# A change to a kernel

A Trainium2 kernel in raw Bass. Each change is traced through the code before it is run; then its result is given, and at the end why.

## The inputs

The reference program's inputs, by name, type and shape:

~~~text
x: float32 [8, 128, 128]
cond_1024: float32 [8, 128]
fside_Bx1x1024x16_0: float32 [8, 1, 128, 16]
L0_cond_router_W: float32 [256, 8]
L0_cond_router_bias: float32 [8]
L0_cond_w1: float32 [128, 256]
L0_cond_w3: float32 [128, 256]
L0_cond_w2: float32 [256, 128]
L0_cond_W1e: float32 [8, 128, 128]
L0_cond_W2e: float32 [8, 128, 128]
L0_ffn_router_w: float32 [8, 128]
L0_ffn_w1: float32 [128, 1536]
L0_ffn_w2: float32 [1536, 128]
L1_cond_W_z: float32 [128, 128]
L1_cond_U_z: float32 [128, 128]
L1_cond_C_z: float32 [128, 128]
L1_cond_b_z: float32 [128]
L1_cond_W_r: float32 [128, 128]
L1_cond_U_r: float32 [128, 128]
L1_cond_C_r: float32 [128, 128]
L1_cond_b_r: float32 [128]
L1_cond_W: float32 [128, 128]
L1_cond_U: float32 [128, 128]
L1_cond_C: float32 [128, 128]
L1_cond_b: float32 [128]
L1_ffn_W1: float32 [8, 128, 512]
L1_ffn_b1: float32 [8, 512]
L1_ffn_W2: float32 [8, 512, 128]
L1_ffn_b2: float32 [8, 128]
L1_ffn_gate_w: float32 [128, 8]
L1_ffn_gate_b: float32 [8]
L1_ffn_temperature: float32 []
L2_cond_W: float32 [128, 128]
L2_cond_fc_bias: float32 [128]
L2_ffn_gate_w: float32 [128, 8]
L2_ffn_gate_b: float32 [8]
L2_ffn_w1: float32 [8, 128, 512]
L2_ffn_b1: float32 [8, 512]
L2_ffn_w2: float32 [8, 512, 128]
L2_ffn_b2: float32 [8, 128]
L3_cond_Wx: float32 [128, 128]
L3_cond_Wh: float32 [128, 128]
L3_cond_b: float32 [128]
L3_ffn_P_w: float32 [64, 128]
L3_ffn_U1: float32 [12, 64]
L3_ffn_U2: float32 [12, 64]
L3_ffn_U3: float32 [12, 64]
L3_ffn_W1: float32 [12, 512, 128]
L3_ffn_W2: float32 [12, 128, 512]
L3_ffn_b2: float32 [12, 128]
~~~

## The kernel

This version passes the check below. Parts that the changes do not touch are left out, as marked.

~~~python
from contextlib import ExitStack
import concourse.bass as bass
from concourse import mybir
F32 = mybir.dt.float32
F32R = mybir.dt.float32r
ALU = mybir.AluOpType
ACT = mybir.ActivationFunctionType
AX = mybir.AxisListType
P = 128
B, T, D = 8, 128, 128
CT = 32
CHUNKS = T // CT
N = CT * B
TILES = N // P
E = 8
E3 = 12
NR3 = 3
F = 512
# ... lines 19 to 23 left out
L0_EARLY = "C0 C1 C2 C3 F0 F1 F2 F3 F4 F5 C4 C5".split()
L0_LATE = "C0 C1 C2 C3 C4 C5 F0 F1 F2 F3 F4 F5".split()
# ... lines 26 to 30 left out
HOLD = 4
MID_SLOT = 7
REST_C = 4
GRU_SLOT = L0_UNITS.index(("F", 5, 0)) + 5
def layer_units(stream, k, first=0, last=LU):
    return [(stream, i, k) for i in range(first, last)]
UNITS = L0_UNITS[:-HOLD] + layer_units("A", 0) + L0_UNITS[-HOLD:]
UNITS += layer_units("B", 0, 0, LU - HOLD)
for k in range(1, CHUNKS):
    UNITS += layer_units("A", k) + layer_units("B", k - 1, LU - HOLD)
    UNITS += layer_units("B", k, 0, LU - HOLD if k < CHUNKS - 1 else LU)
SLOTS = len(UNITS) + 2
AT = {u: n for n, u in enumerate(UNITS)}
A_START = AT["A", 0, 0]
C3 = AT["A", 0, CHUNKS - 1]
SIG_SLOT = [AT["C", 5, k] + 5 for k in range(CHUNKS)]
SIG_SLOT[2] = AT["C", 5, CHUNKS - 1] + 1
SIG_LATE = SIG_SLOT[1]
GELU_AGAIN = AT["F", 5, 1], A_START - 2
UP_HI_SLOTS = [8, 9] + [14 + e for e in range(E - 2)], [A_START + 4 + 2 * e for e in range(E)]
W1_SLOTS = [AT[stream, i, k] for k in (1, 2) for stream, i in zip("AAABBB", (7, 9, 11, 7, 9, 11))]
def unit(n):
    return UNITS[n] if 0 <= n < len(UNITS) else ("", 0, 0)
def fills_y(u):
    return u[0] in "CF" and u[:2] != ("C", 0) or u[0] in "AB" and u[1] % 2 == 1
DOWNS = [n for n, u in enumerate(UNITS) if fills_y(u)]
def gru_steps(n):
    if n >= A_START:
        return [n - A_START + CT] if n - A_START < (CHUNKS - 1) * CT else []
    return []
def beat(n, quarter):
    g = 4 * (n - GRU_SLOT) + quarter
    if not GRU_SLOT <= n < A_START or g // 3 >= CT or g % 3 == 2:
        return None, None
    return (g // 3, None) if g % 3 == 0 else (None, g // 3)
def rnn_steps(n):
    return [2 * (n - C3), 2 * (n - C3) + 1] if C3 <= n < C3 + CT else []
# ... lines 68 to 74 stand in the diff
def x_mid(n):
    names = [(name, unit(n - lag)[2]) for name, lag, place in (
        ("c", 4, ("C", 5)), ("f", 4, ("F", 5)), ("logits", 5, ("C", 5)), ("sum0", 3, ("A", LU - 1)),
        ("sum1", 3, ("B", LU - 1))) if unit(n - lag)[:2] == place]
    return names
def x_late(n):
    names = [("mid", m) for m in range(3) if n == MID_SLOT + m // 2]
    names += [("zp", unit(n - 3)[2])] if unit(n - 3)[:2] == ("A", LU - 1) else []
    names += [(name, 0) for name, slot in (("addr", L3_ADDR), ("score", L3_SCORE)) if slot == n]
    return names
X = []
for n in range(SLOTS):
    X += x_early(n) + x_mid(n) + x_late(n)
X += [("sum1", CHUNKS - 1)]
M_PRO, M_L3 = 2, 3
Y_L3 = 2 * E3 // 4
def m_of(*name):
    return M_PRO + X.index(name)
U0_L3 = len(UNITS)
Y0_L3 = len(DOWNS)
M0_L3 = M_PRO + len(X)
def routed(l, k):
    return 2 * k + l + 1 + ((l, k) == (1, CHUNKS - 1))
def at(start, n):
    return slice(start, start + n)
def made_by_act(n):
    return sum(stream in "FAB" or stream == "C" and i > 1 for stream, i, c in UNITS[:n + 1])
class OwnOrder:
    def __init__(self, engine, sem):
        self.engine, self.sem, self.n = engine, sem, 0
    def __call__(self, instruction):
        instruction.then_inc(self.sem, 1)
        self.n += 1
        self.engine.wait_ge(self.sem, self.n)
def adaln_ffn_program(nc, a, out):
    with ExitStack() as ctx:
        def sb(name, shape, dtype=F32, scope=ctx):
            return scope.enter_context(nc.sbuf_tensor(name, shape, dtype))
# ... lines 113 to 116 left out
        def sem(name):
            return ctx.enter_context(nc.semaphore(name))
# ... lines 119 to 179 left out
        with ExitStack() as layers:
            with ExitStack() as raw:
                l1_up_raw = sb("l1_up_raw", [P, E, F], scope=raw)
# ... lines 183 to 218 left out
        weighted = gated[:, 2:4, :]
        R3 = [sb(name + "_3", [P, NG]) for name in "score sig_a sig_b rank mask gap".split()]
        R3 += [sb(name + "_3", [P, E]) for name in ("top", "den")]
        score = sb("score", [P, NG])
        sig_a = sb("sig_a", [P, NG])
        sig_b = sb("sig_b", [P, NG])
        cmp_a = sb("cmp_a", [P, TILES * E * E])
        cmp_b = sb("cmp_b", [P, TILES * E * E])
        rank = sb("rank", [P, NG])
        mask = sb("mask", [P, NG])
        gap = sb("gap", [P, NG])
        table = sb("table", [P, 1])
        comb = sb("comb", [P, NG])
        comb_x = sb("comb_x", [P, T * B // P * E])
        mix_l = [sb(f"comb_l{l}", [P, TILES, 32]) for l in (1, 2)]
        comb_turned = sb("comb_turned", [P, TILES, 32])
        group_mask = sb("group_mask", [P, P // 32])
        comb_b = sb("comb_b", [P, TILES * E])
        comb_f = [comb_b, sb("comb_odd", [P, TILES * E])]
        mix2 = sb("mix2", [P, TILES, E3])
        top = sb("top", [P, E])
        den = sb("den", [P, E])
        okay = sb("okay", [P, E])
        R12 = [score, sig_a, sig_b, rank, mask, gap, top, den]
        combT_a = sb("combT_a", [P, N])
        combT_b = sb("combT_b", [P, N])
        pair_w = sb("pair_w", [P, 4 * D], F32R)
        dw1 = nc.dram_tensor("dw1", (CHUNKS, E3, N), F32, kind="Internal").ap()
        U = [psum("U0"), psum("U1")]
        Y = [psum("Y0"), psum("Y1")]
        M = [psum("M0"), psum("M1")]
        ZR = psum("ZR")
        HH = psum("HH")
        ident_made, consts = sem("ident_made"), sem("consts")
        ld_first, ld_l0f = sem("ld_first"), sem("ld_l0f")
        ld_x, ld_small, ld_l0, ld_late = sem("ld_x"), sem("ld_small"), sem("ld_l0"), sem("ld_late")
        ld_w13, ld_bias, third_ready = sem("ld_w13"), sem("ld_bias"), sem("third_ready")
        ld_l1, ld_l2, ld_w1, ld_w2 = sem("ld_l1"), sem("ld_l2"), sem("ld_w1"), [sem(f"ld_w2_{third}") for third in range(E3 // 4)]
        u_full = sem("u_full")
        x_turned, x_first, x_rest = sem("x_turned"), sem("x_first"), sem("x_rest")
        y_full, y_free = sem("y_full"), sem("y_free")
        m_full, m_free = sem("m_full"), sem("m_free")
        e_full, ga_full, gd_full = sem("e_full"), sem("ga_full"), sem("gd_full")
        l3_hid = sem("l3_hid")
        set_up = sem("set_up")
        l0_sig, silu_done = sem("l0_sig"), sem("silu_done")
        gru_zr, gru_gates, gru_rh = sem("gru_zr"), sem("gru_gates"), sem("gru_rh")
        gru_hh, gru_cand, gru_h, gru_keep = sem("gru_hh"), sem("gru_cand"), sem("gru_h"), sem("gru_keep")
        l1_split, z_scaled, pre_full, l2_gelu = sem("l1_split"), sem("z_scaled"), sem("pre_full"), sem("l2_gelu")
        up_hi, up_split = sem("up_hi"), (sem("l1_up_split"), sem("l2_up_split"))
        pair_ready, gru_scaled = sem("pair_ready"), sem("gru_scaled")
        w1_turned, w1_hi, w1_split, w2_hi = sem("w1_turned"), sem("w1_hi"), sem("w1_split"), sem("w2_hi")
        w2_turned, w2_split = sem("w2_turned"), sem("w2_split")
        zeros, scaled_odd = sem("zeros"), sem("scaled_odd")
        soft_gap, soft_tanh, comb_ready = sem("soft_gap"), sem("soft_tanh"), sem("comb_ready")
        combT_ready = sem("combT_ready")
        dw_stored, dw_loaded, weighted_full = sem("dw_stored"), sem("dw_loaded"), sem("weighted_full")
        scaled_hi, scaled_all = sem("scaled_hi"), sem("scaled_all")
        l3_hid_hi, l3_hid_all = sem("l3_hid_hi"), sem("l3_hid_all")
        relu_done = sem("relu_done")
        rnn_pre, rnn_h = sem("rnn_pre"), sem("rnn_h")
        l3_consts, l3_ready, out_done = sem("l3_consts"), sem("l3_ready"), sem("out_done")
        dve_own, pool_own = sem("dve_own"), sem("pool_own")
        W13_LOADS, L0_LOADS, L0F_LOADS, L12_LOADS, W1_LOADS, W2_LOADS = 2, 3, 2, 2, 4, 4
        first_loads = [
            (cond[:, :], a["cond_1024"]),
            (rows[:, 0:E], a["L0_cond_router_bias"].unsqueeze(0)),
            (rows[:, E:2 * E], a["L1_ffn_gate_b"].unsqueeze(0)),
            (rows[:, 2 * E:3 * E], a["L2_ffn_gate_b"].unsqueeze(0)),
            (rows[:, 3 * E:], a["L1_ffn_temperature"].unsqueeze(0)),
            (l0_rw[:, :, :], a["L0_cond_router_W"].rearrange("(h d) e -> d h e", h=2)),
            (l0f_rw_in[:, :], a["L0_ffn_router_w"]),
        ]
        small_loads = [
            (gru_c[:, 0:D], a["L1_cond_C_z"]),
            (gru_c[:, D:2 * D], a["L1_cond_C_r"]),
            (gru_c[:, 2 * D:], a["L1_cond_C"]),
            (cond_pair[0:B, :], a["cond_1024"]),
            (cond_pair[32:40, :], a["cond_1024"]),
            (pair_bias[:, 0:D], a["L1_cond_b_z"].unsqueeze(0).to_broadcast([40, D])),
            (pair_bias[:, D:2 * D], a["L1_cond_b_r"].unsqueeze(0).to_broadcast([40, D])),
            (pair_bias[:, 2 * D:3 * D], a["L1_cond_b"].unsqueeze(0).to_broadcast([40, D])),
            (pair_bias[:, 3 * D:], a["L2_cond_fc_bias"].unsqueeze(0).to_broadcast([40, D])),
            (l2_v[:, :].rearrange("i (b r) -> i b r", b=B), a["fside_Bx1x1024x16_0"].rearrange("b o i r -> (o i) b r")),
            (l2_w_in[:, :], a["L2_cond_W"]),
            (b1_in[0:E * Q, :], a["L1_ffn_b1"].rearrange("e (q p) -> (e q) p", p=P)),
            (b1_in[E * Q:, :], a["L2_ffn_b1"].rearrange("e (q p) -> (e q) p", p=P)),
            (l3_p_in[:, :], a["L3_ffn_P_w"]),
        ]
        address_loads = [
            (l3_u_in[0:E3, :], a["L3_ffn_U1"]),
            (l3_u_in[E3:2 * E3, :], a["L3_ffn_U2"]),
            (l3_u_in[2 * E3:, :], a["L3_ffn_U3"]),
        ]
        late_loads = [(gru_w[:, g, :], a["L1_cond_W" + suffix]) for g, suffix in enumerate(("_z", "_r", ""))]
        late_loads += [(gru_u[:, g, :], a["L1_cond_U" + suffix]) for g, suffix in enumerate(("_z", "_r", ""))]
        late_loads += [
            (gate_w[:, 0, :], a["L1_ffn_gate_w"]),
            (gate_w[:, 1, :], a["L2_ffn_gate_w"]),
            (rnn_b[:, :], a["L3_cond_b"].unsqueeze(1)),
            (rnn_w[:, 0, :], a["L3_cond_Wx"]),
            (rnn_w[:, 1, :], a["L3_cond_Wh"]),
        ]
        bias_loads = [(b2[l][at(32 * b, E), :], a[f"L{l + 1}_ffn_b2"]) for l in range(2) for b in range(P // 32)]
        bias_loads += [(l3_b2[at(32 * b, E3), :], a["L3_ffn_b2"]) for b in range(P // 32)]
        FIRST, SMALL, LATE = len(first_loads), len(small_loads) + len(address_loads), len(late_loads)
        def low_of(j):
            return (scaled_all, POOL_FIRST.index(j) + 1) if j in POOL_FIRST else (scaled_odd, (j - 1) // 2)
        def bank_of(*name):
            return M[m_of(*name) % 2]
        block = ctx.enter_context(nc.Block())
        @block.sync
        def _(sp):
            sp.dma_start(x_in, a["x"].rearrange("b t d -> t b d")).then_inc(ld_x, 16)
            sp.dma_start(l0_w13[:, 0, :], a["L0_cond_w1"]).then_inc(ld_w13, 16)
            sp.dma_start(l0_w13[:, 1, :], a["L0_cond_w3"]).then_inc(ld_w13, 16)
            for dst, src in first_loads:
                sp.dma_start(dst, src).then_inc(ld_first, 16)
            sp.dma_start(l0_up[:, :, :], a["L0_cond_W1e"].rearrange("e c h -> c e h")).then_inc(ld_l0, 16)
            sp.dma_start(l0_w2[:, :, :], a["L0_cond_w2"].rearrange("(q p) d -> p q d", p=P)).then_inc(ld_l0, 16)
            sp.dma_start(l0_dn[:, :, :], a["L0_cond_W2e"].rearrange("e h c -> h e c")).then_inc(ld_l0, 16)
            sp.dma_start(l0f_up[:, :], a["L0_ffn_w1"]).then_inc(ld_l0f, 16)
            sp.dma_start(l0f_dn[:, :, :], a["L0_ffn_w2"].rearrange("(q p) d -> p q d", p=P)).then_inc(ld_l0f, 16)
            for dst, src in address_loads:
                sp.dma_start(dst, src).then_inc(ld_small, 16)
            sp.dma_start(l1_up_raw[:, :, :], a["L1_ffn_W1"].rearrange("e d f -> d e f")).then_inc(ld_l1, 16)
            sp.wait_ge(zeros, 4)
            for dst, src in late_loads:
                sp.dma_start(dst, src).then_inc(ld_late, 16)
            sp.dma_start(l1_dn[:, :, :, :], a["L1_ffn_W2"].rearrange("e (q p) d -> p e q d", p=P)).then_inc(ld_l1, 16)
            sp.dma_start(l2_up_raw[:, :, :], a["L2_ffn_w1"].rearrange("e d f -> d e f")).then_inc(ld_l2, 16)
            sp.dma_start(l2_dn[:, :, :, :], a["L2_ffn_w2"].rearrange("e (q p) d -> p e q d", p=P)).then_inc(ld_l2, 16)
            for b in range(W1_LOADS):
                sp.dma_start(stage[at(b * 32, 32), :].rearrange("p (j d) -> p j d", d=32),
                             a["L3_ffn_W1"].rearrange("e (j p) d -> p (e j) d", p=32)[:, :, at(b * 32, 32)]).then_inc(ld_w1, 16)
            for dst, src in bias_loads:
                sp.dma_start(dst, src).then_inc(ld_bias, 16)
            sp.wait_ge(u_full, AT["A", LU - 1, CHUNKS - 1] + 1)
            for third in range(E3 // 4):
                for b in range(W2_LOADS):
                    sp.dma_start(w2_raw[at(b * 32, 32), at(third * 4, 4), :, :, :].rearrange("p e j q h -> p (e j) (q h)"),
                                 a["L3_ffn_W2"].rearrange("e (j o) h -> o (e j) h", o=32)
                                 [:, at(third * 16, 16), at(b * P, P)]).then_inc(ld_w2[third], 16)
            def spread_weights(c):
                sp.wait_ge(comb_ready, 2 * CHUNKS + c + (c > 0))
                for b in range(P // 32):
                    sp.dma_start(dw1[c, :, :].rearrange("e (i b t) -> e i b t", i=TILES, t=32)[:, :, b, :],
                                 turned[at(b * 32, E3), :, :]).then_inc(dw_stored, 16)
                sp.wait_ge(dw_stored, 16 * (P // 32) * (c + 1))
                if c:
                    sp.wait_ge(weighted_full, c * (E3 // 2))
                else:
                    sp.wait_ge(u_full, AT["B", 0, CHUNKS - 1] + 1)
                sp.dma_start(l3_bc[:, :, :].rearrange("p e n -> p (e n)"),
                             dw1[c, :, :].rearrange("e n -> (e n)").unsqueeze(0).to_broadcast([P, N * E3])).then_inc(dw_loaded, 16)
            spread_weights(0)
            for c in range(CHUNKS):
                if c < CHUNKS - 1:
                    spread_weights(c + 1)
                for i in range(TILES):
                    sp.wait_ge(y_free, Y0_L3 + c * Y_L3 + (i + 1) * E3 // 4)
                    for b in range(P // CT):
                        sp.dma_start(out[i * (P // CT) + b, c * CT:(c + 1) * CT, :],
                                     acc_a[b * CT:(b + 1) * CT, i, :]).then_inc(out_done, 16)
            sp.wait_ge(out_done, CHUNKS * B * 16)
        @block.gpsimd
        def _(pool):
# ... lines 386 to 402 left out
            own(pool.affine_select(out=pair, in_=pair, compare_op=ALU.not_equal, fill=1.0,
                                   base=0, pattern=[[0, CT], [-1, B]], channel_multiplier=1))
            own(pool.affine_select(out=pair, in_=pair, compare_op=ALU.not_equal, fill=1.0,
                                   base=-32, pattern=[[0, CT], [-1, B]], channel_multiplier=1))
# ... lines 407 to 428 left out
            for e in range(E):
# ... lines 430 to 432 left out
                nc.gpsimd.tensor_tensor(out=l1_up_lo[:, e, :], in0=l1_up_raw[:, e, :], in1=l1_up_hi[:, e, :],
                                        op=ALU.subtract).then_inc(up_split[0], 1)
            pool.wait_ge(up_split[0], E)
            def gru_keep_of(step):
                h = h_gru[:, at((step - 1) % (2 * CT) * B, B)]
# ... lines 438 to 470 left out
        def _(sc):
            sc.wait_ge(ident_made, 1)
            nc.scalar.activation(table[:, :], ident[:, 0:1], ACT.Tanh)
            def load_small(loads):
                for dst, src in loads:
                    sc.dma_start(dst, src).then_inc(ld_small, 16)
            sc.wait_ge(zeros, 1)
            load_small(small_loads[:9])
            def sigmoid_c():
                sc.wait_ge(m_free, M_PRO)
                nc.scalar.activation(sig_a[:, 0:T * B // P * E], score[:, 0:T * B // P * E], ACT.Sigmoid).then_inc(l0_sig, 1)
            def mid_copies(n):
                if n == MID_SLOT + 1:
                    m = bank_of("mid", 0)
                    sc.wait_ge(m_full, m_of("mid", 0) + 1)
                    nc.scalar.activation(l2_uT[:, :], m[:, 0:P], ACT.Copy)
                    nc.scalar.activation(l2_wT[:, :], m[:, P:2 * P], ACT.Copy).then_inc(m_free, 1)
                if n == MID_SLOT + 2:
                    m = bank_of("mid", 2)
                    sc.wait_ge(m_full, m_of("mid", 2) + 1)
                    sc.wait_ge(m_free, m_of("mid", 1) + 1)
# ... lines 492 to 494 left out
            def gru_gates_of(step):
                sc.wait_ge(gru_zr, 2 * step + 1)
                nc.scalar.activation(zr_s[:, 1, :], HH[:, at(step % CT * B, B)], ACT.Tanh, scale=0.5).then_inc(gru_gates, 1)
                sc.wait_ge(gru_zr, 2 * step + 2)
                nc.scalar.activation(zr_s[:, 0, :], ZR[:, at(step % CT * B, B)], ACT.Tanh, scale=0.5).then_inc(gru_gates, 1)
            def gru_cand_of(step):
                sc.wait_ge(gru_hh, step + 1)
                nc.scalar.activation(cand[:, :], HH[:, at(N + step % CT * B, B)], ACT.Tanh).then_inc(gru_cand, 1)
            def rnn_step(step):
                sc.wait_ge(rnn_pre, step + 1)
                nc.scalar.activation(h3[:, at((step + 1) * B, B)], ZR[:, at(step % CT * B, B)], ACT.Tanh,
                                     bias=rnn_b[:, 0:1]).then_inc(rnn_h, 1)
            def hidden(n):
# ... lines 508 to 510 left out
                sc.wait_ge(u_full, n + 1)
# ... lines 512 to 517 left out
                else:
                    for h in range(2):
                        col = (stream == "B") * E * Q + 2 * i + h
                        last = nc.scalar.activation(gated[:, n % 4, h * N:(h + 1) * N], U[n % 2][:, h * N:(h + 1) * N],
                                                    ACT.Gelu, bias=b1T[:, col:col + 1])
                    last.then_inc(ga_full, 1)
            def square_l0(n):
                stream, i, k = unit(n)
                if stream == "F":
                    sc.wait_ge(relu_done, k * 6 + i + 1)
                    nc.scalar.activation(gated[:, n % 4, :], relu[:, i % 2, :], ACT.Square).then_inc(ga_full, 1)
            def sigmoid_l0(n):
                if n in SIG_SLOT:
                    sc.wait_ge(m_free, m_of("logits", SIG_SLOT.index(n)) + 1)
                    nc.scalar.activation(sig_a[:, 0:TILES * E], score[:, 0:TILES * E], ACT.Sigmoid).then_inc(l0_sig, 1)
            def table_of(func):
                nc.scalar.activation(table[:, :], ident[:, 0:1], func)
            def softmax_tanh(count, n, r=R12):
                sc.wait_ge(soft_gap, count)
                nc.scalar.activation(r[1][:, 0:n], r[5][:, 0:n], ACT.Tanh, scale=0.5).then_inc(soft_tanh, 1)
            def routing(n):
                for l, stream in enumerate("AB"):
                    if unit(n - 1)[:2] == (stream, 0):
                        softmax_tanh(routed(l, unit(n - 1)[2]), TILES * E)
                if n == L3_SCORE + 2:
                    softmax_tanh(2 * CHUNKS, TILES * NR3 * E3, R3)
            def l2_input(n):
                if unit(n - 4)[:2] == ("A", LU - 1):
                    k = unit(n - 4)[2]
                    sc.wait_ge(pre_full, k + 1)
                    nc.scalar.activation(l2_in[:, :], bank_of("zp", k)[:, 0:N], ACT.Gelu).then_inc(l2_gelu, 1)
            def up_high(n):
                for l in range(2):
                    if n not in UP_HI_SLOTS[l]:
                        continue
                    e = UP_HI_SLOTS[l].index(n)
                    if e == 0:
                        sc.wait_ge((ld_l1, ld_l2)[l], 16 * L12_LOADS)
                        if l == 1:
                            sc.wait_ge(y_full, DOWNS.index(AT["C", 5, CHUNKS - 1]) + 1)
                    nc.scalar.activation(up[l][0][:, e, :], (l1_up_raw, l2_up_raw)[l][:, e, :], ACT.Copy).then_inc(up_hi, 1)
            def scaled_first_high(j):
                sc.wait_ge(weighted_full, j + 1)
                sc.wait_ge(u_full, AT["B", 2 * j + 1, CHUNKS - 1] + 1)
                nc.scalar.activation(scaled[0][:, 2 * j:2 * j + 2, :].rearrange("p e n -> p (e n)"), l3_weighted[:, j % 2, :],
                                     ACT.Copy).then_inc(scaled_hi, 1)
            def l3_high(n):
                if n - 1 in AHEAD:
                    scaled_first_high(AHEAD.index(n - 1))
                if n in W1_SLOTS:
                    e = W1_SLOTS.index(n)
                    sc.wait_ge(w1_turned, e + 1)
                    nc.scalar.activation(l3_up[0][:, e, :], l3_up_turned[:, e, :], ACT.Copy).then_inc(w1_hi, 1)
                if 0 <= n - 1 - W2_SLOT < E3:
                    e = n - 1 - W2_SLOT
                    sc.wait_ge(w2_turned, e + 1)
                    nc.scalar.activation(l3_dn[0][:, e, :, :], l3_dn_turned[:, e, :, :], ACT.Copy).then_inc(w2_hi, 1)
            for n in range(A_START):
                for quarter in range(4):
                    gates, cand_step = beat(n, quarter)
                    if gates is not None:
                        gru_gates_of(gates)
                    if cand_step is not None:
                        gru_cand_of(cand_step)
                    if quarter == 0 and n - 1 == SIG_LATE:
                        sigmoid_l0(n - 1)
                        hidden(n - 1)
                        square_l0(n - 1)
                    if quarter == 0 and n == SIG_SLOT[2]:
                        sigmoid_l0(n)
                    if quarter == 0 and n in GELU_AGAIN:
                        table_of(ACT.Gelu)
                    if quarter == 2 and n == SIG_LATE:
                        table_of(ACT.Sigmoid)
                    if quarter == 0:
# ... lines 593 to 621 left out
            for n in range(SLOTS, AHEAD[-1] + 3):
                if n - 2 in AHEAD:
                    scaled_first_high(AHEAD.index(n - 2))
            def idle(*_):
                pass
            def scaled_high(c, j):
                sc.wait_ge(weighted_full, c * (E3 // 2) + j + 1)
                nc.scalar.activation(scaled[0][:, 2 * j:2 * j + 2, :].rearrange("p e n -> p (e n)"), weighted[:, j % 2, :],
                                     ACT.Copy).then_inc(scaled_hi, 1)
            def l3(c, step, route_next):
                for half in range(2):
# ... lines 633 to 636 left out
                    sc.wait_ge(u_full, U0_L3 + c * 2 + half + 1)
                    sc.wait_ge(y_full, Y0_L3 + c * Y_L3)
                    nc.scalar.activation(gated[:, half, :], U[half][:, :], ACT.Gelu).then_inc(l3_hid, 1)
                    sc.wait_ge(l3_hid, 2 * c + half + 1)
# ... lines 641 to 649 left out
            for c in range(2):
                l3(c, lambda s, c=c: rnn_step((c + 2) * CT + s), True)
# ... lines 652 to 654 left out
        def _(dve):
# ... lines 656 to 718 left out
            def h_of(step):
                return h_gru[:, at(step % (2 * CT) * B, B)]
# ... lines 721 to 731 left out
            def split_l1(step):
                if step % CT not in (CT // 2 + 4, CT - 1):
                    return
                half = step % CT == CT - 1
                if half:
                    dve.wait_ge(gru_h, step + 1)
                src = h_gru[:, at(step // CT % 2 * N + half * (N // 2), N // 2)]
# ... lines 739 to 744 left out
            for i in range(2):
                dve.wait_ge(x_turned, i + 1)
                x_part(i, at(0, CT)).then_inc(x_first, 1)
            for i in range(2):
                x_part(i, at(CT, T - CT)).then_inc(x_rest, 1)
# ... lines 750 to 872 left out
            def turn_w1(n):
                if n in W1_SLOTS:
                    e = W1_SLOTS.index(n)
                    if e == 0:
                        dve.wait_ge(ld_w1, 16 * W1_LOADS)
# ... lines 878 to 886 left out
            def turn_w2(n):
                e = n - W2_SLOT
                if 0 <= e < E3:
                    if e % 4 == 0:
                        dve.wait_ge(ld_w2[e // 4], 16 * W2_LOADS)
# ... lines 892 to 923 left out
            def layer_sums(n):
                stream, i, k = unit(n - 3)
                if (stream, i) == ("A", LU - 1):
                    x = x1[:, at(k * N, N)]
                    tt(x, x, taken("sum0", k)[:, 0:N], ALU.add).then_inc(m_free, 1)
                    tt(z1m[:, :].rearrange("p (t b) -> p t b", b=B), taken("zp", k)[:, N:].rearrange("p (t b) -> p t b", b=B),
                       rank_mask[:, 0:B].unsqueeze(1).to_broadcast([P, CT, B]), ALU.mult).then_inc(z_scaled, 1)
                if (stream, i) == ("B", LU - 1):
                    tt(x3[:, at(k * N, N)], x1[:, at(k * N, N)], taken("sum1", k)[:, 0:N], ALU.add).then_inc(m_free, 1)
                stream, i, k = unit(n - 4)
                if (stream, i) == ("A", LU - 1):
                    dve.wait_ge(l2_gelu, k + 1)
                    own(v.tensor_copy(l2_x[0][:, :], l2_in[:, :]))
                    tt(l2_x[1][:, :], l2_in[:, :], l2_x[0][:, :], ALU.subtract).then_inc(m_free, 1)
# ... lines 938 to 960 left out
            def l3_gather(c):
                dve.wait_ge(rnn_h, (c + 1) * CT)
# ... lines 963 to 1017 left out
            def l3_ahead(n):
                if n - 3 in AHEAD and AHEAD.index(n - 3) not in POOL_FIRST:
                    l3_low_first(AHEAD.index(n - 3))
                if n - 1 in AHEAD:
                    l3_scale_first(AHEAD.index(n - 1))
# ... lines 1023 to 1044 left out
                    if quarter == 3:
                        up_low(n)
            for n in range(A_START, SLOTS):
                steps = gru_steps(n)
                taken_late(n - 1)
                for step in steps:
                    gru_reset(step)
                finish(n - 1)
                later = unit(n - 3)[:2] == ("F", 0)
                if not later:
                    add_l0(n - 3, 0)
                    add_l0(n - 3, 1)
                if unit(n - 3)[1] == LU - 1:
                    add_layer(n - 3)
                for step in steps:
                    gru_update(step)
                    split_l1(step)
                take_sums(n)
                for part in range(0 if later else 2, 4):
                    add_l0(n - 3, part)
                layer_sums(n)
                routing(n)
                l3_first(n)
                if unit(n - 3)[1] != LU - 1:
                    add_layer(n - 3)
                up_low(n)
                turn_w1(n)
                turn_w2(n)
                l3_ahead(n)
            def l3_scale(c, j):
                done = c * (E3 // 2) + j
                if j == 0:
                    dve.wait_ge(dw_loaded, 16 * (c + 1))
                dve.wait_ge(scaled_all, done - 1 - E3 // 2 + len(POOL_FIRST))
# ... lines 1079 to 1087 stand in the diff
                if route_next:
                    l3_gather(c + 1)
                    l3_address(m0, M[0])
                    l3_scores(m0 + 1, M[1])
                    l3_compare()
                    l3_mask()
                    softmax_terms(2 * CHUNKS + 2 + c, GR, E3, R3)
                    softmax_combine(GR, E3, comb, R3)
                for e in range(W2_LATE, E3 if c == 0 else 0):
                    w2_low(e)
                sums = m0 + 2 if route_next else m0
                dve.wait_ge(m_full, sums + 1)
                if c:
                    dve.wait_ge(out_done, c * (B * 16))
                v.tensor_copy(acc_a[:, :, :], by_tile(M[0])).then_inc(m_free, 1)
                dve.wait_ge(m_free, sums + 1)
                if route_next:
                    l3_residual(c + 1)
                    l3_weights(c + 1)
                for i in range(TILES):
                    for g in range(E3 // 4):
                        j = i * (E3 // 4) + g
                        dve.wait_ge(y_full, y0 + j + 1)
                        for e4 in range(4):
                            e = 4 * g + e4
                            ins = stt(acc_a[:, i, :], Y[j % 2][:, e4 * D:(e4 + 1) * D], mix2[:, i, e:e + 1], acc_a[:, i, :],
                                      ALU.mult, ALU.add)
                            if e4 < 3:
                                own(ins)
                            else:
                                ins.then_inc(y_free, 1)
                                dve.wait_ge(y_free, y0 + j + 1)
                        late = int(c == CHUNKS - 2)
                        if route_next and j >= late:
# ... lines 1122 to 1127 left out
        def _(pe):
# ... lines 1129 to 1185 left out
            def gru_gates_of(step):
# ... lines 1187 to 1192 left out
                if step % CT == 0:
                    pe.wait_ge(m_free, m_of("f", step // CT) + 1)
                    gru_inputs(step // CT)
                h = h_gru[:, at((step - 1) % (2 * CT) * B, B)]
                for g in (1, 0):
                    mm((ZR, HH)[g][:, at(step % CT * B, B)], gru_u[:, g, :], h, False, False, True).then_inc(gru_zr, 1)
            def gru_cand_of(step):
                pe.wait_ge(gru_rh, step + 1)
                mm(HH[:, at(N + step % CT * B, B)], gru_u[:, 2, :], rh[:, :], False, False, True).then_inc(gru_hh, 1)
            def rnn_inputs(c):
                if c:
                    pe.wait_ge(rnn_h, c * CT)
                mm(ZR[:, 0:N], rnn_w[:, 0, :], x3[:, at(c * N, N)], True, False, True)
            def rnn_step(step):
                if step:
                    pe.wait_ge(rnn_h, step)
                mm(ZR[:, at(step % CT * B, B)], rnn_w[:, 1, :], h3[:, at(step * B, B)], False, False, True).then_inc(rnn_pre, 1)
# ... lines 1210 to 1217 left out
            def project(n, halves=(0, 1)):
                stream, i, k = unit(n)
                if not stream:
                    return
                if 0 in halves:
                    project_waits(n)
                for h in halves:
                    u = U[n % 2][:, h * N:(h + 1) * N]
                    if stream in "AB":
                        cols = at((2 * i + h) % Q * P, P)
                        last = mm3(u, [w[:, i // 2, cols] for w in up[stream == "B"]],
                                   [x[:, :] for x in (l1_x, l2_x)[stream == "B"]], True, True)
                    elif stream == "F":
                        last = mm(u, l0f_up[:, at((2 * i + h) * P, P)], c0[k % 2][:, :])
                    else:
                        w = l0_w13[:, i, h * P:(h + 1) * P] if i < 2 else l0_up[:, 2 * (i - 2) + h, :]
                        last = mm(u, w, xT[:, k * N:(k + 1) * N])
                if 1 in halves:
                    last.then_inc(u_full, 1)
            def project_waits(n):
                stream, i, k = unit(n)
                if n == 0:
                    pe.wait_ge(ld_w13, 16 * W13_LOADS)
                    pe.wait_ge(x_first, 2)
                if n == 2:
                    pe.wait_ge(ld_l0, 16 * L0_LOADS)
                if (stream, i, k) == ("F", 0, 0):
                    pe.wait_ge(ld_l0f, 16 * L0F_LOADS)
                if (stream, i) == ("F", 0):
                    pe.wait_ge(m_free, m_of("c", k) + 1)
                if (stream, i) == ("A", 0):
                    pe.wait_ge(l1_split, 2 * (k + 1))
                if (stream, i) == ("B", 0):
                    pe.wait_ge(m_free, m_of("zp", k) + 1)
                if stream in "AB" and k == 0 and i % 2 == 0:
                    pe.wait_ge(up_split[stream == "B"], i // 2 + 1)
                if n >= 2:
                    wait_hidden(n - 2)
            def down_layer(n):
                stream, i, k = unit(n)
                e, t, last_half = i // 2, i % 2, n + (i % 2 == 0)
                j = DOWNS.index(last_half)
                if t == 0:
                    pe.wait_ge(ga_full, made_by_act(last_half))
                    pe.wait_ge(y_free, j - 1)
                    if (e, k) == (0, 0):
                        pe.wait_ge((ld_l1, ld_l2)[stream == "B"], 16 * L12_LOADS)
                for q in range(Q):
                    hid = gated[:, (last_half - 1 + q // 2) % 4, at((q % 2) * N + t * P, P)]
                    last = mm(Y[j % 2][:, t * D:(t + 1) * D], hid, dn[stream == "B"][:, e, q, :], q == 0, q == Q - 1)
                if t == 1:
                    last.then_inc(y_full, 1)
            def down(n, halves=(0, 1)):
                stream, i, k = unit(n)
                if not stream or (stream, i) == ("C", 0):
                    return
                if stream in "AB":
                    down_layer(n)
                    return
                j = DOWNS.index(n)
                if j == 0 and 0 in halves:
                    pe.wait_ge(x_rest, 2)
                if 0 in halves:
                    wait_hidden(n)
                    if j >= 2:
                        pe.wait_ge(y_free, j - 1)
                y = Y[j % 2]
                for t in halves:
                    for h in range(2):
                        hid = gated[:, n % 4, h * N + t * P:h * N + (t + 1) * P]
                        if stream == "C" and i == 1:
                            last = mm(y[:, t * D:(t + 1) * D], hid, l0_w2[:, h, :], h == 0, h == 1)
                        elif stream == "C":
                            last = mm(y[:, (2 * t + h) * D:(2 * t + h + 1) * D], hid, l0_dn[:, 2 * (i - 2) + h, :])
                        elif i < 2:
                            last = mm(y[:, (2 * t + h) * D:(2 * t + h + 1) * D], hid, l0f_dn[:, 2 * i + h, :])
                        else:
                            last = mm(y[:, t * D:(t + 1) * D], hid, l0f_dn[:, 2 * i + h, :], h == 0, h == 1)
                if 1 in halves:
                    last.then_inc(y_full, 1)
            def logits(n):
                stream, i, k = unit(n)
                if not stream or stream not in "AB" or i:
                    return
                if stream == "A":
                    pe.wait_ge(gru_h, (k + 1) * CT)
# ... lines 1304 to 1356 left out
                wait_m(idx)
                mm(bank[0:DA, 0:N], l3_pT[:, :], l3_in).then_inc(m_full, 1)
            def l3_scores(addr_idx, idx, bank):
                wait_m(idx)
                pe.wait_ge(m_free, addr_idx + 1)
                for i in range(TILES):
                    last = mm(bank[:, i * NR3 * E3:(i + 1) * NR3 * E3], addr[:, i * P:(i + 1) * P], l3_uT[:, :])
                last.then_inc(m_full, 1)
            def l3_first(n):
                if n == L3_ADDR:
                    l3_address(0, m_of("addr", 0), bank_of("addr", 0))
                if n == L3_SCORE:
                    l3_scores(m_of("addr", 0), m_of("score", 0), bank_of("score", 0))
            for n in range(A_START):
                for quarter in range(4):
                    gates, cand_step = beat(n, quarter)
                    if gates is not None:
                        gru_gates_of(gates)
                    if cand_step is not None:
                        gru_cand_of(cand_step)
                    if quarter < 2:
                        project(n, (quarter,))
                    else:
                        if quarter == 2:
                            sums_l0(n)
                        down(n - 2, (quarter - 2,))
                if n == 1:
                    router_c()
                if n == MID_SLOT:
                    later_set_up()
                if n == MID_SLOT + 1:
                    address_set_up()
            for n in range(A_START, SLOTS):
                rnn = rnn_steps(n)
# ... lines 1391 to 1397 stand in the diff
                    if step % CT == 0:
                        rnn_inputs(step // CT)
                    rnn_step(step)
# ... lines 1401 to 1407 stand in the diff
                l3_first(n)
            layer_sum(len(UNITS) + 2)
            def l3(c, step, route_next):
                m0, y0 = M0_L3 + c * M_L3, Y0_L3 + c * Y_L3
                n = 0
                for half in range(2):
                    for h in range(2):
                        for e in range(E3):
                            if half == h == 0 and e % 2 == 0:
                                if c:
                                    pe.wait_ge(scaled_all, (c - 1) * (E3 // 2) + len(POOL_FIRST) + e // 2 + 1)
                                else:
                                    pe.wait_ge(*low_of(e // 2))
                            q = 2 * half + h
                            last = mm3(U[half][:, h * N:(h + 1) * N], [w[:, e, q * P:(q + 1) * P] for w in l3_up],
                                       [x[:, e, :] for x in scaled], e == 0, e == E3 - 1)
                            if h == 1 and e == E3 - 1:
                                last.then_inc(u_full, 1)
                            n += 1
                            if n % 3 == 0:
                                step(n // 3 - 1)
                            if n == 8 and route_next:
                                l3_address(c + 1, m0, M[0])
                            if n == 14 and route_next:
                                l3_scores(m0, m0 + 1, M[1])
                pe.wait_ge(l3_ready, 2 * c + 2)
                wait_m(m0 + 2 if route_next else m0)
                pe.wait_ge(third_ready, c + 1)
                for i in range(TILES):
                    mm(M[0][:, i * D:(i + 1) * D], dwT_third[:, i * P:(i + 1) * P], l3_b2[:, :], True, False)
                    last = mm(M[0][:, i * D:(i + 1) * D], x3_c[:, i * P:(i + 1) * P], ident[:, :], False, True)
                last.then_inc(m_full, 1)
                n = 0
                for i in range(TILES):
# ... lines 1442 to 1461 left out
            for c in range(2):
                rnn_inputs(c + 2)
                l3(c, lambda s, c=c: rnn_step((c + 2) * CT + s), True)
            l3(2, idle, True)
            l3(CHUNKS - 1, idle, False)
_INS = ["x", "cond_1024", "fside_Bx1x1024x16_0", "L0_cond_router_W", "L0_cond_router_bias", "L0_cond_w1", "L0_cond_w3",
        "L0_cond_w2", "L0_cond_W1e", "L0_cond_W2e", "L0_ffn_router_w", "L0_ffn_w1", "L0_ffn_w2", "L1_cond_W_z",
        "L1_cond_U_z", "L1_cond_C_z", "L1_cond_b_z", "L1_cond_W_r", "L1_cond_U_r", "L1_cond_C_r", "L1_cond_b_r",
        "L1_cond_W", "L1_cond_U", "L1_cond_C", "L1_cond_b", "L1_ffn_W1", "L1_ffn_b1", "L1_ffn_W2", "L1_ffn_b2",
# ... lines 1471 to 1487 left out
~~~

## The check

Each version is built for the chip and then run in the instruction-level simulator with its race detector on. The run must end, and the outputs must be finite and agree with the reference within bounds. A version can fail by a data race, a semaphore race, a deadlock, NaN or inf, wrong values, a read of memory that it has not written, or a refusal by the build. The simulator fills memory that was never written with NaN and refuses most reads of bytes that still belong to an earlier tile.

## Change 1, to the kernel above

~~~diff
--- before.py
+++ after.py
@@ -68,7 +68,7 @@
 L3_ADDR, L3_SCORE, L3_DW, W2_SLOT = [C3 + CT // 2 + i for i in (0, 1, 9, 6)]
 POOL_FIRST = [0, 1, 2, 4]
 W2_LATE = 6
-AHEAD = [C3 + CT - 4 + j for j in range(E3 // 2)]
+AHEAD = [C3 + CT - 3 + j for j in range(E3 // 2)]
 def x_early(n):
     stream, i, k = unit(n)
     return [("logits0", k)] if (stream, i) == ("A", 0) else [("logits1", k)] if (stream, i) == ("B", 0) else []
@@ -1079,9 +1079,9 @@
                 tt(weighted[:, j % 2, :].rearrange("p (e n) -> p e n", e=2), bc_of(j),
                    l3_in.unsqueeze(1).to_broadcast([P, 2, N]), ALU.mult).then_inc(weighted_full, 1)
             add_layer(len(UNITS) - 1)
-            layer_sums(len(UNITS) + 2)
             for n in range(SLOTS, AHEAD[-1] + 4):
                 l3_ahead(n)
+            layer_sums(len(UNITS) + 2)
             def l3(c, route_next):
                 m0, y0 = M0_L3 + c * M_L3, Y0_L3 + c * Y_L3
                 own(v.tensor_copy(mix2[:, :, :], comb[:, :].rearrange("p (i r e) -> p i r e", i=TILES, r=NR3)[:, :, 1, :]))
@@ -1391,7 +1391,7 @@
                 for step in gru_steps(n):
                     gru_gates_of(step)
                 logits(n)
-                project(n)
+                down(n - 2)
                 for step in gru_steps(n):
                     gru_cand_of(step)
                 for step in rnn[:1]:
@@ -1401,7 +1401,7 @@
                 sums_l0(n)
                 layer_sum(n)
                 l2_pre(n)
-                down(n - 2)
+                project(n)
                 for step in rnn[1:]:
                     rnn_step(step)
                 l2_inner(n)
~~~

### Trace

1. Hunks in order.
   - `AHEAD` starts at `C3 + CT - 3` instead of `- 4`. This shifts the calls that fill `l3_weighted` and `scaled`, and the semaphores `weighted_full`, `scaled_hi`, `scaled_all`, `scaled_odd`.
   - On VectorE, `layer_sums(len(UNITS) + 2)` moves behind the tail `l3_ahead` loop (x3, M bank, `m_free`).
   - On TensorE, in the late loop, `down(n - 2)` takes the place of `project(n)` (Y, gated, `y_full`).
   - `project(n)` goes behind `sums_l0`, `layer_sum` and `l2_pre` (U, `u_full`, reads of `l1_x`/`l2_x`).

2. Slot numbers. `i // 2` indexes E=8 experts, so LU=16. With HOLD=4, chunk k of A starts at A_START+32k; C3 = A_START+96. After it come 16 A units, 4 B units of chunk 2 and 16 of chunk 3. So len(UNITS) = C3+36, SLOTS = C3+38.

3. Does the later AHEAD drop a call? AHEAD is now C3+29..C3+34. VectorE's last low part is at n-3 = C3+34, n = C3+37, still inside `range(A_START, SLOTS)`. Its tail `range(SLOTS, AHEAD[-1] + 4)` is (C3+38, C3+38), empty. ScalarE's tail is (C3+38, C3+37), also empty, and its in-loop call comes by C3+36 even with an extra slot of lag. All six j are produced.

4. Is `scaled` written too early? `sc.wait_ge(u_full, AT["B", 2 * j + 1, CHUNKS - 1] + 1)` guards it explicitly; j=5 needs unit C3+31, and the work now comes later.

5. The `layer_sums` move crosses an empty loop, so VectorE's order is unchanged.

6. Gated ring: `hidden(n)` overwrites slot n%4 after `u_full` n+1. The last reader of that slot is at latest `down` in iteration n-1, before `project(n)`. Skill pages state that matmuls complete in program order, so this holds.

7. Can `down` now deadlock? For even i it waits `ga_full, made_by_act(last_half)` with last_half = n-1, before the candidate matmul of slot n. `project(n-1)` was issued one iteration before. A cycle needs ScalarE to place `gru_cand_of` of slot n ahead of `hidden(n-1)`; ScalarE's late loop is left out, so this is not charged. Y is guarded by `pe.wait_ge(y_free, j - 1)`.

8. What did the old order project, then `l2_pre`, protect? Let a = AT["A",15,k], k≥1. Units a+1..a+4 are B 12..15 of chunk k-1; a+5 is ("B",0,k). `project(a+4)` reads `l2_x` of chunk k-1 through `mm3`. VectorE at slot a+4, where `unit(n - 4)` is A 15, runs `dve.wait_ge(l2_gelu, k + 1)` and then `own(v.tensor_copy(l2_x[0][:, :], l2_in[:, :]))`: it overwrites the same buffer.

9. Where is `l2_pre`? Its body is left out, but it is bounded. "zp" is a late item of slot a+3, and `z_scaled` follows that result. `project` of ("B",0,k) at a+5 waits for the zp bank's `m_free`, which needs `l2_gelu`, hence `pre_full`; before the change `project` preceded `l2_pre` in a slot. So `pre_full` had to be raised by slot a+4, after that slot's `project` if TensorE's order was the protection.

10. Before: project(a+4), then l2_pre, `pre_full`, `l2_gelu`, overwrite. The B 15 matmuls finished before `pre_full` could fire. After: l2_pre comes first, so `pre_full` fires with B 15 of chunk k-1 unissued. First occurrence: k=1, a = A_START+47, slot A_START+51.

11. Does another line close it? `layer_sums` waits only for `l2_gelu` there, no `u_full`. VectorE's `add_layer` in that slot concerns unit a+1. TensorE waits for nothing between l2_pre and project that orders the overwrite: project(a+4) has `wait_hidden(n - 2)` only. A closing order remains if ScalarE runs `hidden(a+4)`, with its `u_full` wait, ahead of `l2_input`. That line is left out. The printed remnants hint at a lag: early code calls `hidden(n - 1)` in slot n in one place, and the tail tests `n - 2 in AHEAD` while `l3_high` tests `n - 1`, which fits `l3_high` being called with n-1. With `hidden(n-1)` in slot n, only unit a+3 is covered when `l2_gelu` fires.

12. M banks: sum0 at a+3, zp at a+3, logits1 at a+5, sum1 at a+7; each is two items behind freed ones, so moving the sums ahead of `project` adds no visible cycle. RNN: the first step per slot waits for the previous slot's `rnn_h`, as before.

13. Weighing: the forecast is an unordered overwrite of `l2_x` by VectorE against TensorE's read for B 15 of the previous chunk. A race detector would report it before wrong values. The remaining doubt is ScalarE's unseen order, which could close the race or, less likely, produce a hang.

Verdict before the run: it fails with a data race (chance of passing: 33 in 100).

### Result

The version failed with a data race.

~~~text
RaceCondition: Single-core race (core 0)
WRITE(l2_x_hi) without proper synchronization with prior op READ(l2_x_hi) which is PE instruction #1093, but this WRITE is only synchronized with PE instructions through #1088.
Prior Instruction I-7019 :  PE Matmult out=[dt.float32@U1_set+256:[[512, 128], [1, 256]]] in=[dt.float32r@l2_x_hi_set:[[256, 128], [1, 256]], dt.float32r@l2_up_lo_set+3968:[[4096, 128], [1, 128]]] start_tensor_calc=False stop_tensor_calc=False tile_size=(128, 128) tile_position=(0, 0) 
Current Instruction I-4152 : DVE TensorCopy wait:S[l2_gelu]>=2 out=[dt.float32r@l2_x_hi_set:[[256, 128], [1, 256]]] in=[dt.float32@l2_in_set:[[256, 128], [1, 256]]]  update:S[dve_own]++1
~~~

## Trying a fix

Steps 8 to 11 found this. `S[l2_gelu]>=2` is k=1; the read's `U1_set+256` and `l2_up_lo_set+3968` are B 15, second half, PE instruction #1093, while the write is synchronized only through #1088. VectorE has to wait for that unit's `u_full`.

~~~diff
--- before.py
+++ after.py
@@ -934,4 +934,6 @@
                 if (stream, i) == ("A", LU - 1):
                     dve.wait_ge(l2_gelu, k + 1)
+                    if k:
+                        dve.wait_ge(u_full, AT["B", LU - 1, k - 1] + 1)
                     own(v.tensor_copy(l2_x[0][:, :], l2_in[:, :]))
                     tt(l2_x[1][:, :], l2_in[:, :], l2_x[0][:, :], ALU.subtract).then_inc(m_free, 1)
~~~

Unit B 15 of chunk k-1 raises `u_full` to its index plus one on its last matmul, so both `l2_x` writes follow every read of the old chunk. The new wait needs `project` of the same slot, which asks only for `hidden` two units back, so no cycle is visible. The moved `down` in the recurrent slots after C3, where ScalarE's order is left out, could still hide a deadlock; that is the main doubt. Chance of passing: 77 in 100.

The patched version passed the check.

The pass confirms that waiting for B 15's `u_full` before the copy orders both `l2_x` writes, and that no deadlock follows in the simulator; the patched version was not run on a chip. It cures the fault and keeps every hunk of the change. The overlap that the wait rules out, of the copy with `project` of that slot, is the race itself, and the kernel before the change did not have it. `project(n)` placed ahead of `l2_pre(n)` is another place to mend. No run tested the hunks singly.

## Why change 1 failed

Before the change, `project(n)` stood before `l2_pre(n)`. The Trainium skill's tensor engine page says that matmuls start and complete in program order, so `pre_full`, read as the result of the left-out `l2_pre`, covered the reads of `l2_x` with no wait naming them. A chip is exposed too: engines meet only at semaphores, and B 15 could multiply chunk 1's inputs. Not run.

The trace in hindsight. Steps 8 to 10 decided it. Step 9 placed `l2_pre` by inference, its body being left out; step 11's ScalarE lag was a guess about left-out lines, drawn from printed remnants. The failing run settles the doubt of step 11: nothing on ScalarE ordered the overwrite behind B 15. That run stopped at the race and left the hang questions of steps 7, 12 and 13 open. The patched version keeps the moved `down` and ran to its end, so no such hang occurred in the simulator, and no second fault showed.

To carry over. When matmuls move behind another matmul on the same queue, check whether that other one's semaphore was what let another engine overwrite the moved ones' operands, even when no wait mentions them.
